# A change to a kernel

A Trainium2 kernel in Tile. Each change is traced through the code before it is run; then its result is given, and at the end why.

## The inputs

From the reference program:

~~~python
kernel_name = 'mk_prb_d2_jaxref_r8_d4d57d'
~~~

The reference program's inputs, by name, type and shape:

~~~text
L0_attn_X: float32 [8, 256, 128]
L0_attn_ln_g: float32 [128]
L0_attn_ln_b: float32 [128]
L0_attn_W_up1: float32 [256, 128]
L0_attn_conv_w: float32 [256, 1, 4]
L0_attn_conv_b: float32 [256]
L0_attn_W_ll: float32 [288, 256]
L0_attn_b_ll: float32 [288]
L0_attn_A_log: float32 [256, 16]
L0_attn_W_up2: float32 [256, 128]
L0_attn_W_down: float32 [128, 256]
L0_attn_b_down: float32 [128]
L0_ffn_Wr: float32 [128, 8]
L0_ffn_W1: float32 [8, 128, 512]
L0_ffn_b1: float32 [8, 512]
L0_ffn_W2: float32 [8, 512, 128]
L0_ffn_b2: float32 [8, 128]
L1_attn_Wq: float32 [8, 16, 16]
L1_attn_Wk: float32 [8, 16, 16]
L1_attn_Wv: float32 [8, 16, 16]
L1_attn_W1: float32 [128, 128]
L1_attn_W2: float32 [128, 128]
L1_attn_gn_w: float32 [128]
L1_attn_gn_b: float32 [128]
L1_ffn_Wr: float32 [128, 16]
L1_ffn_br: float32 [16]
L1_ffn_W1: float32 [16, 128, 512]
L1_ffn_b1: float32 [16, 512]
L1_ffn_W2: float32 [16, 512, 128]
L1_ffn_b2: float32 [16, 128]
~~~

## The kernel

This version passes the check below. Parts that the changes do not touch are left out, as marked.

~~~python
from contextlib import ExitStack
import concourse.bass as bass
import concourse.tile as tile
from concourse import mybir
from concourse.masks import make_identity
from concourse._compat import with_exitstack
F32 = mybir.dt.float32
I32 = mybir.dt.int32
BF16 = mybir.dt.bfloat16
AF = mybir.ActivationFunctionType
ALU = mybir.AluOpType
AX = mybir.AxisListType
PSUM = bass.MemoryType.PSUM
P = 128
NB = 8
L = 256
NT = NB * L
NC = NT // P
DM = 128
D = 256
ND = D // P
N = 16
K = 4
E0 = 8
CAP = 512
NS = CAP // P
LO = 32
HI = CAP // LO
DI = 512
NH = DI // P
E1 = 16
HEADS = 8
HD = DM // HEADS
EPS = 1e-5
BLK = 512
NBLK = NT // BLK
NG = 4
EXP_LN = 6
PADL = L + K - 1
SB = 3
BK = 64
T1 = 2 * NT // P + E1 - 1
ROW1 = DM + 2
WB = DI + NH * DM + NH
EDGES = L // BK - 1
CROW = 32
BCW = CROW + N
FRONT = 11
@with_exitstack
def block_kernel(ctx: ExitStack, tc: tile.TileContext, a: dict, out: bass.AP):
    nc = tc.nc
    def bc(ap, axis, n):
        shape = list(ap.shape)
        shape.insert(axis, n)
        return ap.unsqueeze(axis).to_broadcast(shape)
    const = ctx.enter_context(tc.tile_pool(name="const", bufs=1))
    dram = ctx.enter_context(tc.tile_pool(name="dram", bufs=1, space=bass.MemoryType.DRAM))
    xn_d = dram.tile([NT, DM + E0], F32, name="xn_d")
    acc_d = dram.tile([NT, DM], F32, name="acc_d")
    xs_d = dram.tile([T1 * P, ROW1], F32, name="xs_d")
    C_d = dram.tile([NB, N * L], F32, name="C_d")
    y_d = dram.tile([2 * NT + T1 * P, DM], F32, name="y_d")
    ident = const.tile([P, P], F32, name="ident")
    make_identity(nc, ident)
    ones = const.tile([P, P], F32, name="ones")
    nc.gpsimd.memset(ones, 1.0)
    triu = const.tile([P, P], F32, name="triu")
    nc.gpsimd.affine_select(
        out=triu, in_=ones, compare_op=ALU.is_gt, fill=0.0, base=0,
        pattern=[[1, P]], channel_multiplier=-1,
    )
    eye = const.tile([P, BK], F32, name="eye")
    nc.vector.tensor_reduce(
        eye, ident.rearrange("p (r j) -> p j r", j=BK), AX.X, ALU.add
    )
    step = const.tile([P, BK], F32, name="step")
    nc.vector.tensor_copy(step, eye)
    nc.vector.tensor_sub(step[:, 1:], step[:, 1:], eye[:, 0 : BK - 1])
    less = const.tile([P, BLK // BK], F32, name="less")
    nc.vector.tensor_scalar(less, eye[:, 0 : BLK // BK], -1.0, None, ALU.mult)
    ones_b = const.tile([P, P], BF16, name="ones_b")
    nc.vector.tensor_copy(ones_b, ones)
    triu_b = const.tile([P, P], BF16, name="triu_b")
    nc.vector.tensor_copy(triu_b, triu)
    eps_t = const.tile([P, 1], F32, name="eps_t")
    nc.gpsimd.memset(eps_t, EPS)
    iota_i = const.tile([P, P], I32, name="iota_i")
    nc.gpsimd.iota(iota_i, pattern=[[1, P]], base=0, channel_multiplier=0)
    iota_f = const.tile([P, P], F32, name="iota_f")
    nc.vector.tensor_copy(iota_f, iota_i)
    tok_i = const.tile([P, 2, NC], I32, name="tok_i")
    nc.gpsimd.iota(tok_i[:, 0, :], pattern=[[0, NC]], base=0, channel_multiplier=NC)
    nc.gpsimd.iota(tok_i[:, 1, :], pattern=[[1, NC]], base=0, channel_multiplier=0)
    tok_f = const.tile([P, 2, NC], F32, name="tok_f")
    nc.vector.tensor_copy(tok_f, tok_i)
    runs = const.tile([P, E0, NC], F32, name="runs")
    nc.gpsimd.memset(runs, 1.0)
    nc.gpsimd.memset(runs[:, :, 0:1], 0.0)
    runs1 = const.tile([P, E1, NC], F32, name="runs1")
    nc.gpsimd.memset(runs1, 1.0)
    nc.gpsimd.memset(runs1[:, :, 0:1], 0.0)
    zrow = const.tile([P, DM + 1], F32, name="zrow")
    nc.gpsimd.memset(zrow, 0.0)
    free_i = const.tile([P, T1], I32, name="free_i")
    nc.gpsimd.iota(free_i, pattern=[[P, T1]], base=2 * NT, channel_multiplier=1)
    xs_v = xs_d.rearrange("(t p) d -> p t d", p=P)
    unused = []
    rev_i = const.tile([P, E1], I32, name="rev_i")
    nc.gpsimd.iota(rev_i, pattern=[[-1, E1]], base=E1, channel_multiplier=0)
    rev_f = const.tile([P, E1], F32, name="rev_f")
    nc.vector.tensor_copy(rev_f, rev_i)
    def load(name, shape, src=None, pool=const):
        t = pool.tile(shape, F32, name=name + "_sb")
        tf = t.rearrange("p a b -> p (a b)") if src is not None and len(src.shape) < len(shape) else t
        nc.sync.dma_start(tf, a[name] if src is None else src)
        return t
    mid = ctx.enter_context(tc.tile_pool(name="mid", bufs=1))
    ypr = mid.tile([P, NC, DM], F32, name="ypr")
    def order(i, j):
        tc.add_manual_dep(
            i.ins, j.ins.name,
            mybir.DependencyInfo(mybir.DependencyClass.NoSync, mybir.DependencyReason.DATA),
            reason="order",
        )
    def after_all(i, *groups):
        for g in groups:
            for j in g:
                tc.add_manual_dep(
                    i.ins, j.ins.name,
                    mybir.DependencyInfo(mybir.DependencyClass.Sync, mybir.DependencyReason.DATA),
                    reason="rows by index",
                )
    with ExitStack() as l0:
        ET = mybir.EngineType
        l0.enter_context(tc.manual_schedule(engines={ET.PE, ET.Activation, ET.DVE, ET.Pool}))
        main = l0.enter_context(tc.tile_pool(name="main", bufs=1))
        ps_u = l0.enter_context(tc.tile_pool(name="ps_u", bufs=2, space=PSUM))
        ps_y = l0.enter_context(tc.tile_pool(name="ps_y", bufs=1, space=PSUM))
        ps_m = l0.enter_context(tc.tile_pool(name="ps_m", bufs=2, space=PSUM))
        py = ps_y.tile([P, 2, 2 * L], F32, name="py")
        pyv = py[:, :, 0:L].rearrange("p i (d l) -> p i d l", d=ND)
        tab = py[:, 0, L:]
        def bank(name, shape):
            return ps_m.tile(shape, F32, name=name, tag="m")
        def exp_and_ln():
            nc.scalar.add_instruction(
                mybir.InstLoadActFuncSet(
                    name=nc.get_next_instruction_name(), act_func_set_id=EXP_LN, ins=[], outs=[]
                )
            )
        dg = main.tile([P, ND, N, BK], F32, name="dg")
        sc = main.tile([P, E0, NC], F32, name="sc")
        XnT = main.tile([P, NB, PADL], F32, name="XnT")
        wcv = main.tile([P, K, D], F32, name="wcv")
        An = main.tile([P, ND, N], F32, name="An")
        rA = main.tile([P, ND, N], F32, name="rA")
        def load0(*args):
            return load(*args, pool=main)
        x = main.tile([P, NC, DM], F32, name="x", tag="c8")
        xv = a["x"].rearrange("(c p) d -> p c d", p=P)
        for q in range(4):
            nc.sync.dma_start(x[:, 4 * q : 4 * q + 4, :], xv[:, 4 * q : 4 * q + 4, :])
        alog = load0("alog", [P, ND, N], a["alog"].rearrange("(c p) n -> p c n", p=P))
        wup1 = load0("wup1", [P, D])
        conv_w = main.tile([P, K, D], F32, name="conv_w", tag="Cb", bufs=3)
        nc.sync.dma_start(
            conv_w.rearrange("p k d -> p (k d)"),
            a["conv_w"].rearrange("k d -> (k d)").partition_broadcast(P),
        )
        ln_g = load0("ln_g", [P, 1])
        ln_b = load0("ln_b", [P, 1])
        wr0 = load0("wr0", [P, E0])
        conv_b = load0("conv_b", [P, ND])
        NK = (1 << SB) - 1
        bits = main.tile([P, 30 // SB, NK], I32, name="bits")
        nc.sync.dma_start(
            bits.rearrange("p a b -> p (a b)"),
            a["bits"].rearrange("a b -> (a b)").partition_broadcast(P),
        )
        wup2 = load0("wup2", [P, D])
        wll = load0("wll", [P, ND, D + BCW], a["wll"].rearrange("(c p) e -> p c e", p=P))
        bll_d = load0("bll_d", [P, ND])
        bll_bc = load0("bll_bc", [BCW, 1])
        bdown = load0("bdown", [P, DM], a["bdown"].partition_broadcast(P))
        b1_0 = load0("b1_0", [P, E0, NH])
        wdown = main.tile([P, ND, 2, DM], F32, name="wdown_sb")
        for j in range(2):
            nc.sync.dma_start(
                wdown[j * BK : (j + 1) * BK],
                a["wdown"].rearrange("(c i p) e -> p c i e", p=BK, i=2),
            )
        b2x = load0("b2x", [P, NB, DM])
        st = main.tile([P, NC, 6], F32, name="st")
        mv = main.tile([P, NC, 2], F32, name="mv")
        sd = main.tile([P, NC], F32, name="sd")
        exp_and_ln()
        nc.scalar.activation(An, alog, AF.Exp)
        nc.scalar.activation(sd[:, 0:1], eps_t, AF.Sqrt)
        nc.gpsimd.memset(XnT[:, :, 0 : K - 1], 0.0)
        for c in range(NC):
            if c == 8:
                nc.vector.tensor_scalar(An, An, -1.0, None, ALU.mult)
                nc.vector.reciprocal(rA, An)
            nc.vector.bn_stats(st[:, c, :], x[:, c, :])
            nc.vector.bn_aggr(mv[:, c, :], st[:, c, :])
        nc.scalar.activation(sd, mv[:, :, 1], AF.Sqrt, bias=eps_t)
        for dc in range(ND):
            for n in range(0, N, 8):
                nc.gpsimd.tensor_tensor(
                    dg[:, dc, n : n + 8], bc(eye, 1, 8), bc(rA[:, dc, n : n + 8], 2, BK), ALU.mult
                )
        nc.gpsimd.tensor_tensor(wcv, bc(wup1, 1, K), conv_w, ALU.mult)
        rs = main.tile([P, NC], F32, name="rs")
        nc.vector.reciprocal(rs, sd)
        vi = main.tile([P, NC], F32, name="vi")
        nc.vector.tensor_mul(vi, mv[:, :, 1], rs)
        nc.vector.tensor_mul(vi, vi, rs)
        nc.scalar.activation(vi, vi, AF.Sqrt, bias=eps_t)
        nm = main.tile([P, NC], F32, name="nm")
        nc.vector.scalar_tensor_tensor(nm, mv[:, :, 0], -1.0, rs, ALU.mult, ALU.mult)
        xn = main.tile([P, NC, DM], F32, name="xn", tag="d8")
        xh = main.tile([P, NC, DM], F32, name="xh", tag="a8")
        def normalize(c):
            nc.vector.tensor_scalar(
                xn[:, c, :], x[:, c, :], mv[:, c, 0:1], rs[:, c : c + 1], ALU.subtract, ALU.mult
            )
        normalize(0)
        nc.vector.reciprocal(vi, vi)
        rv = main.tile([P, NC], F32, name="rv")
        nc.vector.tensor_mul(rv, rs, vi)
        nc.vector.tensor_mul(nm, nm, vi)
        xnT = main.tile([P, NT], F32, name="xnT", tag="b8")
        pts = {}
        def transposes(h, lo, src, nm_):
            if lo == 0:
                pts[h, nm_] = ps_u.tile([P, 8, P], F32, name=f"pt_{nm_}{h}", tag="u")
            for j in range(lo, lo + 4):
                nc.tensor.transpose(pts[h, nm_][:, j, :], src[:, 8 * h + j, :], ident)
        for h in range(2):
            for g in range(2):
                q = 2 * h + g
                cols = slice(q * BLK, (q + 1) * BLK)
                for c in range(4 * q, 4 * q + 4):
                    nc.scalar.activation(
                        xh[:, c, :], x[:, c, :], AF.Identity,
                        bias=nm[:, c : c + 1], scale=rv[:, c : c + 1],
                    )
                    if c:
# ... lines 249 to 251 left out
                nc.scalar.activation(
                    XnT[:, 2 * q : 2 * q + 2, K - 1 :],
                    pts[h, "xh"][:, 4 * g : 4 * g + 4, :].rearrange("p (b j) l -> p b (j l)", j=2),
                    AF.Identity, bias=ln_b, scale=ln_g,
                )
                nc.vector.tensor_copy(
                    xnT[:, cols], pts[h, "xn"][:, 4 * g : 4 * g + 4, :].rearrange("p j l -> p (j l)")
                )
        xn_dv = xn_d.rearrange("(p c) d -> p c d", p=P)
        nc.sync.dma_start(xn_dv[:, :, 0:DM], xn)
        xm = {}
        gate, delta, xT, BT, xE = {}, {}, {}, {}, {}
        def front(q):
            cols = slice(q * BLK, (q + 1) * BLK)
            win = slice(2 * q, 2 * q + 2)
            xq = main.tile([P, ND, BLK], F32, name=f"xm{q}", tag="xm", bufs=2)
            gq = main.tile([P, 2, ND, 2, P], F32, name=f"gate{q}", tag="gate", bufs=2)
            xm[q], gate[q] = xq, gq
            for dc in range(ND):
                for h in range(2):
                    pu = bank(f"pu{dc}_{h}_{q}", [P, L])
                    for k in range(K):
                        nc.tensor.matmul(
                            pu, wcv[:, k, dc * P : (dc + 1) * P], XnT[:, 2 * q + h, k : k + L],
                            start=(k == 0), stop=(k == K - 1),
                        )
                    nc.scalar.activation(
                        xq[:, dc, h * L : (h + 1) * L], pu, AF.Silu if q == 0 else AF.Identity,
                        bias=conv_b[:, dc : dc + 1],
                    )
                    yield
            for i in range(2):
                pg = bank(f"pg{i}_{q}", [P, ND, 2, P])
                for dc in range(ND):
                    for j in range(2):
                        nc.tensor.matmul(
                            pg[j * BK : (j + 1) * BK, dc],
                            wup2[:, dc * P + i * BK : dc * P + (i + 1) * BK],
                            XnT[:, win, K - 1 + j * P : K - 1 + (j + 1) * P],
                            start=True, stop=True,
                        )
                if q == 0:
                    nc.scalar.activation(gq[:, i], pg, AF.Silu)
                else:
                    nc.scalar.copy(gq[:, i], pg)
            yield
            if q:
                for f in (
                    xq.rearrange("p d l -> p (d l)"), gq.rearrange("p i d b l -> p (i d b l)")
                ):
                    nc.scalar.activation(f, f, AF.Silu)
            exp_and_ln()
            dq = main.tile([P, ND, BLK], F32, name=f"delta{q}", tag="delta", bufs=2)
            z = main.tile([P, ND, BLK], F32, name=f"z{q}", tag="z")
            w = main.tile([P, ND, BLK], F32, name=f"w{q}", tag="w")
            delta[q] = dq
            for dc in range(ND):
                pd = bank(f"pd{dc}_{q}", [P, BLK])
                for kc in range(ND):
                    nc.tensor.matmul(
                        pd, wll[:, kc, dc * P : (dc + 1) * P], xq[:, kc, :],
                        start=(kc == 0), stop=(kc == ND - 1),
                    )
                nc.scalar.activation(dq[:, dc, :], pd, AF.Relu, bias=bll_d[:, dc : dc + 1])
                nc.scalar.activation(z[:, dc, :], pd, AF.Abs, bias=bll_d[:, dc : dc + 1])
                yield
            nc.scalar.activation(z, z, AF.Exp, scale=-1.0)
            nc.scalar.activation(w, z, AF.Identity, bias=ones[:, 0:1])
            pb = bank(f"pbc{q}", [BCW, BLK])
            for kc in range(ND):
                nc.tensor.matmul(
                    pb, wll[:, kc, D:], xq[:, kc, :], start=(kc == 0), stop=(kc == ND - 1)
                )
            BC = main.tile([BCW, BLK], F32, name=f"BC{q}", tag="BC")
            nc.scalar.activation(BC, pb, AF.Identity, bias=bll_bc)
            CB = main.tile([N, BLK], F32, name=f"CB{q}", tag="CB")
            nc.scalar.copy(CB, BC[CROW:])
            nc.sync.dma_start(
                C_d[2 * q : 2 * q + 2].rearrange("b (n l) -> n b l", l=L),
                BC[CROW:, :].rearrange("n (b l) -> n b l", l=L),
            )
            yield
            nc.vector.tensor_mul(CB, CB, BC[0:N])
            nc.vector.scalar_tensor_tensor(z, w, -1.0, z, ALU.add, ALU.subtract)
            nc.scalar.activation(w, w, AF.Ln)
            BTq = main.tile([P, 8, N + 2], F32, name=f"BT{q}", tag="BT", bufs=2)
            BT[q] = BTq
            pbt = bank(f"pbt{q}", [P, 8, N + 2])
            own = [(slice(0, BK), slice(2, N + 2)), (slice(BK, P), slice(0, N))]
            for rows, at in own:
                for j in range(8):
                    nc.tensor.matmul(
                        pbt[rows, j, at], BC[0:N, j * BK : (j + 1) * BK], ident[0:N, 0:N],
                        start=True, stop=True,
                    )
            for rows, at in own:
                nc.scalar.copy(BTq[rows, :, at], pbt[rows, :, at])
            pe = bank(f"pe{q}", [P, D + N])
            ends = [slice(r * BK, r * BK + BLK // BK) for r in range(2)]
            at = slice(BK - 1, L - BK, BK)
            for kc in range(ND + 1):
                for rows in ends:
                    xw = (xq[:, kc] if kc < ND else BC[0:N])[:, BK - 1 :: BK]
                    nc.tensor.matmul(
                        pe[rows, kc * P : min((kc + 1) * P, D + N)], xw,
                        ident if kc < ND else ident[0:N, 0:N], start=True, stop=True,
                    )
            xe = main.tile([P, D + N], F32, name=f"xe{q}", tag="xe", bufs=2)
            be = main.tile([P, 2, N, EDGES], F32, name=f"be{q}", tag="be", bufs=2)
            for rows in ends:
                nc.scalar.copy(xe[rows], pe[rows])
            for rows in ends:
                nc.gpsimd.tensor_tensor(
                    be[rows],
                    bc(less[rows].rearrange("p (b e) -> p b e", b=2)[:, :, 0:EDGES], 2, N),
                    bc(xe[rows, D:], 1, 2).unsqueeze(3).to_broadcast([BLK // BK, 2, N, EDGES]),
                    ALU.mult,
                )
            xE[q] = xe, be
            for i in range(2):
                px = bank(f"pxT{q}_{i}", [P, 2, D])
                for c in range(2):
                    for kc in range(ND):
                        nc.tensor.transpose(
                            px[:, c, kc * P : (kc + 1) * P],
                            xq[:, kc, (2 * i + c) * P : (2 * i + c + 1) * P], ident,
                        )
                b = 2 * q + i
                xTb = main.tile([P, 2, D], F32, name=f"xT{b}", tag="xT", bufs=3)
                xSb = main.tile([P, 2, D], F32, name=f"xS{b}", tag="xS", bufs=3)
                nc.scalar.copy(xTb, px)
                nc.sync.dma_start(xSb[0:BK], xTb[BK:P])
                nc.sync.dma_start(xSb[BK:P], xTb[0:BK])
                xT[b] = xTb, xSb
                if i == 0:
                    nc.gpsimd.tensor_sub(dq, dq, z)
                    yield
            nc.vector.tensor_add(dq, dq, w)
            complete.add(q)
            yield
            if q == 0:
                pr = bank("prA", [N, D])
                for dc in range(ND):
                    nc.tensor.transpose(pr[:, dc * P : (dc + 1) * P], rA[:, dc, :], ident)
# ... lines 396 to 408 left out
        rAT = main.tile([N, D], F32, name="rAT")
        idx = main.tile([P, E0, NS], I32, name="idx")
        gs = main.tile([P, E0, NS], F32, name="gs")
        GT = main.tile([P, P], F32, name="GT")
# ... lines 413 to 416 left out
        def small(name, dt=F32, **kw):
            return main.tile([P, E0, NC], dt, name=name, **kw)
        def search():
            for i in range(30 // SB):
# ... lines 421 to 423 left out
                ge = main.tile([P, NK, E0, NC], BF16, name=f"ge{i}", tag="ge")
# ... lines 425 to 427 left out
                cp = main.tile([P, NK, E0], BF16, name=f"cp{i}", tag="cp", bufs=2)
# ... lines 429 to 436 left out
                keep = main.tile([P, NK, E0], I32, name=f"keep{i}", tag="keep", bufs=2)
                nc.vector.tensor_scalar(keep, pc, CAP - 0.5, None, ALU.is_ge)
                m = main.tile([P, E0], I32, name=f"m{i}", tag="m", bufs=2)
# ... lines 440 to 444 left out
            def before(v, inc, tag):
                pp = bank(f"pp_{tag}", [P, E0, NC])
                ppf = pp.rearrange("p e c -> p (e c)")
                nc.tensor.matmul(ppf, triu, v.rearrange("p e c -> p (e c)"), start=True, stop=False)
                nc.tensor.matmul(ppf, ones, inc.rearrange("p e c -> p (e c)"), start=False, stop=True)
                return pp
            def runs_before(v, tag):
                inc = small(f"inc_{tag}", tag="inc")
                nc.vector.tensor_tensor_scan(
                    inc.rearrange("p e c -> p (e c)"), runs.rearrange("p e c -> p (e c)"),
                    v.rearrange("p e c -> p (e c)"), 0.0, ALU.mult, ALU.add,
                )
                nc.vector.tensor_sub(inc, inc, v)
                return inc
# ... lines 459 to 463 left out
            cgt = main.tile([P, E0], F32, name="cgt")
# ... lines 465 to 470 left out
            room = main.tile([P, E0], F32, name="room")
# ... lines 472 to 477 left out
            G = main.tile([P, 2, NB, E0], F32, name="G", tag="rr")
# ... lines 479 to 499 left out
        def select(e):
            ol = main.tile([P, NC, LO], BF16, name=f"ol{e}", tag="ol")
# ... lines 502 to 504 left out
            oh = main.tile([P, NC, HI], F32, name=f"oh{e}", tag="oh")
# ... lines 506 to 508 left out
            rr = main.tile([P, NC, 2, HI], BF16, name=f"rr{e}", tag="rr")
# ... lines 510 to 518 left out
            tk = main.tile([P, 2, NS], I32, name=f"tk{e}", tag="tk", bufs=2)
# ... lines 520 to 524 left out
            xg = main.tile([P, NS, DM + E0], F32, name=f"xg{e}", tag="xg", bufs=2)
# ... lines 526 to 536 left out
            if e % 4 == 0:
                XgT[e // 4] = main.tile(
# ... lines 539 to 558 left out
        def experts():
            w12 = {}
            def weights(e):
                w1 = main.tile([P, DI], F32, name=f"w1_{e}", tag="w1", bufs=2)
                nc.sync.dma_start(w1, a["w1_0"][e])
                w2 = main.tile([P, NH, DM], F32, name=f"w2_{e}", tag="w2", bufs=2)
                nc.sync.dma_start(w2, a["w2_0"][e].rearrange("(c p) m -> p c m", p=P))
                w12[e] = w1, w2
            weights(0)
            late = None
            for e in range(E0):
# ... lines 570 to 572 left out
                ht = main.tile([P, NH, CAP], F32, name=f"ht{e}", tag=("c8", "d8")[e % 2])
# ... lines 574 to 592 left out
                for s in range(NS):
# ... lines 594 to 599 left out
                    oc = main.tile([P, DM], F32, name=f"oc{e}_{s}", tag="oc", bufs=4)
# ... lines 601 to 608 left out
        PER = len(units) // NB
        Bd, Cb, pys, U, ab, hh = {}, {}, {}, {}, {}, {}
        def spread_c(b, g):
            t = main.tile([P, NG, L], F32, name=f"Cb{b}_{g}", tag="Cb", bufs=3)
            nc.sync.dma_start(
                t.rearrange("p n l -> p (n l)"),
                C_d[b, g * NG * L : (g + 1) * NG * L].partition_broadcast(P),
            )
            Cb[b, g] = t
        def spread_b(b, g):
            t = main.tile([P, 4, 2, BK], F32, name=f"Bd{b}_{g}", tag="Bd", bufs=3)
            j = 4 * (b % 2)
            engine = nc.gpsimd if 4 * b + g < 6 else nc.vector
            for i in range(2):
                w = slice(2 * i, 2 * i + 2)
                engine.tensor_tensor(
                    t[:, w], step.unsqueeze(1).unsqueeze(1).to_broadcast([P, 2, 2, BK]),
                    bc(BT[b // 2][:, j + 2 * i : j + 2 * i + 2, NG * g + 2 : NG * g + 4], 3, BK),
                    ALU.mult,
                )
            Bd[b, g] = t
        def x_times_b(k):
            b, g, dc = units[k]
            U[k] = ps_u.tile([P, NG, L], F32, name=f"u{k}", tag="u")
            for c in range(2):
                for half in range(2):
                    for r in range(2):
                        rows = slice(r * BK, (r + 1) * BK)
                        t0 = c * P + half * BK
                        nc.tensor.matmul(
                            U[k][:, 2 * r : 2 * r + 2, t0 : t0 + BK],
                            xT[b][r ^ half][rows, c, dc * P : (dc + 1) * P],
                            Bd[b, g][rows, 2 * c + half],
                            start=(c == 0 and half == 0), stop=False,
                        )
            for r in range(2):
                rows = slice(r * BK, r * BK + BLK // BK)
                n = NG * g + 2 * r
                nc.tensor.matmul(
                    U[k][:, 2 * r : 2 * r + 2, BK:L:BK], xE[b // 2][0][rows, dc * P : (dc + 1) * P],
                    xE[b // 2][1][rows, b % 2, n : n + 2, :], start=False, stop=True,
                )
        def decays(k):
            b, g, dc = units[k]
            assert b // 2 in complete
            ab[k] = main.tile([P, NG, L], F32, name=f"ab{k}", tag="ab", bufs=3)
            for n in range(NG):
                nc.scalar.activation(
                    ab[k][:, n, :], delta[b // 2][:, dc, (b % 2) * L : (b % 2 + 1) * L], AF.Exp,
                    scale=An[:, dc, g * NG + n : g * NG + n + 1],
                )
        def steps(k):
            hh[k] = main.tile([P, NG, L], F32, name=f"h{k}", tag="h", bufs=4)
            for n in range(NG):
                i = nc.vector.tensor_tensor_scan(
                    hh[k][:, n, :], U[k][:, n, :], ab[k][:, n, :], 0.0, ALU.add, ALU.mult
                )
            return i
        def times_c(k, w):
            b, g, dc = units[k]
            nc.gpsimd.tensor_mul(hh[k][:, w], hh[k][:, w], Cb[b, g][:, w])
        def sums(k):
            b, g, dc = units[k]
            assert b // 2 in surplus
            for n in range(-1 if g == 0 else 0, NG):
                for i, j in ((0, 0), (1, 1), (0, 1), (1, 0)):
                    rows, cols = slice(i * BK, (i + 1) * BK), slice(j * BK, (j + 1) * BK)
                    if n < 0:
                        w, t0 = eye[rows, :], (b % 2) * L + j * P
                        src = xm[b // 2][rows, dc, t0 : t0 + P]
                    else:
                        w, src = dg[rows, dc, g * NG + n, :], hh[k][rows, n, j * P : (j + 1) * P]
                    nc.tensor.matmul(
                        pyv[cols, i, dc, :], w, src, start=(n < 0 and dc == 0),
                        stop=(k % PER == PER - 1 and n == NG - 1),
                    )
        def gated(b):
            t = gate[b // 2][:, :, :, b % 2, :]
            nc.vector.tensor_mul(t, pyv, t)
        def down(b):
            po = [bank(f"pyo{b}_{j}", [P, DM]) for j in range(2)]
            for d in range(ND):
                for i in range(2):
                    for j in range(2):
                        rows = slice(j * BK, (j + 1) * BK)
                        nc.tensor.matmul(
                            po[j], gate[b // 2][rows, i, d, b % 2, :], wdown[rows, d, i, :],
                            start=(d == 0 and i == 0), stop=False,
                        )
            for j in range(2):
                rows = slice(j * BK, (j + 1) * BK)
                nc.tensor.matmul(po[j], GT[rows, :], b2x[rows, b, :], start=False, stop=True)
            for j in range(2):
                nc.scalar.copy(ypr[:, 2 * b + j, :], po[j])
        pl = bank("pl", [P, NC, E0])
        for c in range(NC):
            nc.tensor.matmul(
                pl[:, c, :], xnT[:, c * P : (c + 1) * P], wr0, start=True, stop=True
            )
        mx = main.tile([P, NC], F32, name="mx")
        nc.vector.tensor_reduce(mx, pl, AX.X, ALU.max)
        ex = main.tile([P, NC, E0], F32, name="ex")
        nc.vector.tensor_tensor(ex, pl, bc(mx, 2, E0), ALU.subtract)
        exp_and_ln()
        nc.scalar.activation(ex, ex, AF.Exp)
        sm = main.tile([P, NC], F32, name="sm")
        nc.vector.tensor_reduce(sm, ex, AX.X, ALU.add)
        nc.vector.reciprocal(sm, sm)
        nc.vector.tensor_mul(ex, ex, bc(sm, 2, E0))
        nc.sync.dma_start(xn_dv[:, :, DM:], ex)
        nc.vector.tensor_copy(sc, ex.rearrange("p c e -> p e c"))
        nc.vector.memset(thr, 0)
        find = search()
        next(find)
        front0 = front(0)
        for i in range(FRONT - 1):
            next(front0)
            if i % 2 and i < 10:
                next(find)
        spread_c(0, 0)
        spread_b(0, 0)
        spread_b(0, 1)
        decays(0)
        x_times_b(0)
        decays(1)
        def base():
            for h in range(4):
                t = x[:, 4 * h : 4 * h + 4, :]
                nc.gpsimd.tensor_add(t, t, xn[:, 4 * h : 4 * h + 4, :])
                yield
                nc.gpsimd.tensor_add(t, t, bc(bdown, 1, 4))
                yield
            acc0.append(nc.sync.dma_start(acc_d.rearrange("(p c) d -> p c d", p=P), x))
        acc0 = []
        running = [front0, find, base()]
        START = {0: front(1), 16: front(2), 32: front(3)}
        SEL0 = None
        parts = 0
        chains, fronts = [], []
        chosen = 0
        PACE = 5
        work = experts()
        for k in range(len(units) + 4):
            if k in START:
                fronts = [START[k]]
                first_unit = k + 16
                running.insert(0, START[k])
            if k < len(units):
                if k >= PER + 2 and (k - 2) % PER == 0:
                    gated((k - 2) // PER - 1)
                b, g, dc = units[k]
                scanned = steps(k)
            downs = PER + 4 <= k < len(units) and (k - 4) % PER == 0
            part = None
            hidden = parts % 5 == 0 and parts // 5 in ready and not downs
            if parts % 5:
                part = next(work, None)
                parts += 1
# ... lines 767 to 777 left out
            if k + 2 < len(units):
                decays(k + 2)
                if dc == 0:
                    spread_c(*units[k + 2][0:2])
            if k + 4 < len(units) and dc == 0:
                spread_b(*units[k + 4][0:2])
            if k < len(units):
                if k >= PER + 4 and (k - 4) % PER == 0:
                    down((k - 4) // PER - 1)
            elif k == len(units) + 1:
                gated(NB - 1)
            elif k == len(units) + 2:
                down(NB - 1)
            for t in list(running):
                if t in chains and part == "hidden":
                    continue
                if t in fronts:
                    late = k + 15 - fronts.count(t) > first_unit
                    if (downs or part == "hidden") and not late:
                        continue
                    fronts.append(t)
                if next(t, 0) == 0:
                    running.remove(t)
                    if t is find:
                        SEL0 = k + 1
            if SEL0 is not None and k >= SEL0 and (k - SEL0) % PACE == 0 and chosen < E0:
                t = select(chosen)
                chains.append(t)
                next(t)
                running.append(t)
                chosen += 1
            if k == 20:
                i = nc.sync.dma_start(xs_v[:, :, 0 : DM + 1], bc(zrow, 1, T1))
                after_all(i, [scanned])
                unused.append(i)
            if k == 40:
                with nc.allow_non_contiguous_dma(reason="one word of each row"):
                    unused.append(
                        nc.sync.dma_start(xs_v[:, :, DM + 1 :], free_i.bitcast(F32).unsqueeze(2))
                    )
        for _ in work:
# ... lines 819 to 824 left out
    main = l1.enter_context(tc.tile_pool(name="main1", bufs=1))
    work = l1.enter_context(tc.tile_pool(name="work1", bufs=2))
    ps_a = l1.enter_context(tc.tile_pool(name="ps_a", bufs=6, space=PSUM))
    ps_r = l1.enter_context(tc.tile_pool(name="ps_r", bufs=2, space=PSUM))
    def bank1(name, shape):
        return ps_a.tile(shape, F32, name=name, tag="a")
    x1 = main.tile([P, NC, DM], F32, name="x1")
    accv = acc_d.rearrange("(p c) d -> p c d", p=P)
    quarter = [slice(4 * q, 4 * q + 4) for q in range(4)]
    for qs in quarter:
        after_all(nc.sync.dma_start(x1[:, qs, :], accv[:, qs, :]), added)
    wr1 = load("wr1", [P, E1])
    br1 = load("br1", [P, E1], a["br1"].partition_broadcast(P))
    wq = [load(f"wq{g}", [P, P]) for g in range(2)]
    wk = [load(f"wk{g}", [P, P]) for g in range(2)]
# ... lines 840 to 847 left out
    vz = [main.tile([P, 4, HEADS, 2 * HD], F32, name=f"vz{i}") for i in range(2)]
    for t in vz:
        nc.gpsimd.memset(t, 0.0)
    xk = main.tile([P, NC, 2, ROW1], F32, name="xk")
    for k in range(2):
        nc.gpsimd.iota(
            xk[:, :, k, DM + 1].bitcast(I32), pattern=[[1, NC]], base=k * NT,
            channel_multiplier=NC,
        )
    xn = xk[:, :, 0, 0:DM]
    st = main.tile([P, NC, 6], F32, name="st1")
    mv = main.tile([P, NC, 2], F32, name="mv1")
    sd = main.tile([P, NC], F32, name="sd1")
    rs = main.tile([P, NC], F32, name="rs1")
    xnT = main.tile([P, NT], F32, name="xn1T")
    pw = bank1("pw", [P, P])
    nc.tensor.matmul(pw, wvT, cen, start=True, stop=True)
    wv = const.tile([P, P], F32, name="wv")
    nc.scalar.copy(wv, pw)
    nc.scalar.activation(sd[:, 0:1], eps_t, AF.Sqrt)
    pl = bank1("pl1", [P, NC, E1])
    def deviation(q):
        qs = quarter[q]
        nc.vector.tensor_add(x1[:, qs, :], x1[:, qs, :], ypr[:, qs, :])
        for c in range(4 * q, 4 * q + 4):
            nc.vector.bn_stats(st[:, c, :], x1[:, c, :])
        for c in range(4 * q, 4 * q + 4):
            nc.vector.bn_aggr(mv[:, c, :], st[:, c, :])
        nc.scalar.activation(sd[:, qs], mv[:, qs, 1], AF.Sqrt, bias=eps_t)
    def normal(q):
        qs = quarter[q]
        nc.vector.reciprocal(rs[:, qs], sd[:, qs])
        pt = bank1(f"pt1_{q}", [P, BLK])
        for c in range(4 * q, 4 * q + 4):
            nc.vector.tensor_scalar(
                xn[:, c, :], x1[:, c, :], mv[:, c, 0:1], rs[:, c : c + 1],
                ALU.subtract, ALU.mult,
            )
        for j in range(4):
            nc.tensor.transpose(pt[:, j * P : (j + 1) * P], xn[:, 4 * q + j, :], ident)
        nc.scalar.copy(xnT[:, q * BLK : (q + 1) * BLK], pt)
    def logits(q):
        for c in range(4 * q, 4 * q + 4):
            nc.tensor.matmul(
                pl[:, c, :], xnT[:, c * P : (c + 1) * P], wr1, start=True, stop=True
            )
    deviation(0)
# ... lines 895 to 902 left out
    decay = main.tile([P, HEADS, 3 * P], F32, name="decay_sb")
    last = nc.vector.tensor_copy(rs[:, 0:1], rs[:, 0:1])
    after_all(nc.sync.dma_start(decay, a["decay"]), [last])
    qk = {}
    def project_qk(q, g):
        for nm, w in (("q", wq[g]), ("k", wk[g])):
            t = main.tile([P, BLK], F32, name=f"{nm}T{g}_{q}", tag=f"{nm}T{g}", bufs=2)
            pq = bank1(f"p{nm}{g}_{q}", [P, BLK])
            nc.tensor.matmul(pq, w, xnT[:, q * BLK : (q + 1) * BLK], start=True, stop=True)
            nc.scalar.copy(t, pq)
            qk[q, nm, g] = t
    def project_v(q):
        pv = bank1(f"pv{q}", [P, 4, DM])
        for j in range(4):
            c = 4 * q + j
            nc.tensor.matmul(pv[:, j, :], xnT[:, c * P : (c + 1) * P], wv, start=True, stop=True)
        for g in range(2):
            nc.scalar.copy(
                vz[q % 2].rearrange("p c (i g) e -> p c i g e", g=2)[:, :, :, g, g * HD : (g + 1) * HD],
                pv.rearrange("p c (i g e) -> p c i g e", g=2, e=HD)[:, :, :, g, :],
            )
    pr = main.tile([P, NC, E1], F32, name="pr")
    nc.vector.tensor_add(pr, pl, bc(br1, 1, NC))
    mx = main.tile([P, NC], F32, name="mx1")
# ... lines 927 to 931 left out
    sm = main.tile([P, NC], F32, name="sm1")
# ... lines 933 to 935 left out
    sg = main.tile([P, NT], F32, name="sg")
# ... lines 937 to 941 left out
    left = main.tile([P, NC, E1], F32, name="left")
    hits = []
    for k in range(2):
# ... lines 945 to 947 left out
        hit = main.tile([P, NC, E1], F32, name=f"hit{k}")
# ... lines 949 to 970 left out
    def decayed(b, g, ps):
        sts = []
        for i in range(4):
            t = work.tile([P, 3 * P], F32, name=f"st{b}_{g}_{i}", tag="st", bufs=8)
            done = nc.vector.tensor_mul(t, ps[i], decay[:, 2 * i + g, :])
            sts.append(t)
        if 4 <= 2 * b + g - 1 + 4 < AHEAD:
            weights(2 * b + g + 3, done)
        return sts
    def values(b, g, sts, pret):
        b0 = (b % 2) * L
        z = vz[(b // 2) % 2]
        for part in range(2):
            for i in range(4):
                cols = slice(part * 2 * P, (part + 2) * P if part == 0 else 3 * P)
                nc.tensor.matmul(
                    pret[32 * i : 32 * i + 32, b0 + part * P : b0 + L],
                    z[:, 2 * (b % 2) + part, 2 * i + g, :], sts[i][:, cols],
                    start=(g == 0 and part == 0), stop=(g == 1 and part == 1),
                )
    def norm(q, pret):
        cols = slice(q * BLK, (q + 1) * BLK)
        sq = work.tile([P, BLK], F32, name=f"sq{q}", tag="sq", bufs=2)
        nc.scalar.activation(sq, pret, AF.Square)
        rt = work.tile([P, BLK], F32, name=f"rt{q}", tag="rt", bufs=2)
# ... lines 996 to 999 left out
        nc.scalar.activation(sq, pvar, AF.Sqrt, bias=eps_t)
# ... lines 1001 to 1016 left out
    mark = main.tile([P, E1, NC], F32, name="mark")
# ... lines 1018 to 1020 left out
    mark_b = main.tile([P, E1, NC], BF16, name="mark_b")
    nc.vector.tensor_copy(mark_b, mark)
    inc = main.tile([P, E1, NC], F32, name="inc1")
# ... lines 1024 to 1027 left out
    last_b = main.tile([P, E1], BF16, name="last_b")
    nc.vector.tensor_copy(last_b, inc[:, :, NC - 1])
    exc_b = main.tile([P, E1, NC], BF16, name="exc_b")
# ... lines 1031 to 1042 left out
    tl_i = main.tile([P, E1], I32, name="tl_i")
    nc.vector.tensor_scalar(tl_i, pn, float(P - 1), None, ALU.add)
    nc.vector.tensor_scalar(tl_i, tl_i, 7, None, ALU.logical_shift_right)
    tl = main.tile([P, E1], F32, name="tl")
    nc.vector.tensor_copy(tl, tl_i)
    end = main.tile([P, E1], F32, name="end")
    nc.vector.tensor_tensor_scan(end, ones[:, 0:E1], tl, 0.0, ALU.mult, ALU.add)
    base = main.tile([P, E1], F32, name="base")
    nc.vector.tensor_sub(base, end, tl)
    place = main.tile([P, E1, NC], F32, name="place")
# ... lines 1053 to 1056 left out
    for k in range(2):
        nc.vector.tensor_mul(hits[k], hits[k], place.rearrange("p e c -> p c e"))
        t = main.tile([P, NC], I32, name=f"pos{k}")
# ... lines 1060 to 1063 left out
    tb = main.tile([P, T1, E1], F32, name="tb")
    nc.vector.tensor_tensor(tb, bc(end, 1, T1), bc(iota_f[:, 0:T1], 2, E1), ALU.is_le)
    bank_f = main.tile([P, T1], F32, name="bank_f")
    nc.vector.tensor_reduce(bank_f, tb, AX.X, ALU.add)
    bank_i = main.tile([P, T1], I32, name="bank_i")
# ... lines 1069 to 1081 left out
    gt1 = main.tile([P, NC, E1], F32, name="gt1")
    nc.vector.tensor_mul(gt1, pr, mark.rearrange("p e c -> p c e"))
    gT = main.tile([E1, NT], F32, name="gT")
    def gate_rows(q):
        pt = bank1(f"pgt{q}", [E1, BLK])
        for j in range(4):
            nc.tensor.transpose(pt[:, j * P : (j + 1) * P], gt1[:, 4 * q + j, :], ident)
        nc.scalar.copy(gT[:, q * BLK : (q + 1) * BLK], pt)
    G = 4
    AHEAD = 12
    xt, ws, xTs, hids = {}, {}, {}, {}
    def rows(g):
        n = min(G, T1 - G * g)
        t = work.tile([P, G, ROW1], F32, name=f"xt{g}", tag="xt", bufs=4)
        after_all(nc.sync.dma_start(t[:, 0:n, :], xs_v[:, G * g : G * g + n, :]), unused, sent)
        xt[g] = t
    def weights(t, after=None):
        w = work.tile([P, WB], F32, name=f"wb{t}", tag="wb", bufs=AHEAD)
        b = nc.sync.value_load(bank_i[0:1, t : t + 1], min_val=0, max_val=E1 - 1)
        i = nc.sync.dma_start(w, a["bank"][bass.ds(b, 1)].rearrange("o p d -> (o p) d"))
        if after is not None:
            after_all(i, [after])
        ws[t] = w
    put = []
    def tile_in(t):
        pt = bank1(f"pxt{t}", [P, P])
        nc.tensor.transpose(pt, xt[t // G][:, t % G, 0:DM], ident)
        xTs[t] = work.tile([P, P], F32, name=f"xT{t}", tag="xT", bufs=3)
        nc.vector.tensor_copy(xTs[t], pt)
    def tile_hidden(t):
# ... lines 1112 to 1117 left out
        hids[t] = work.tile([P, NH, P], F32, name=f"hid{t}", tag="hid", bufs=3)
# ... lines 1119 to 1123 left out
    def tile_out(t):
        w, xr = ws[t], xt[t // G][:, t % G, :]
        py = bank1(f"py1_{t}", [P, DM])
# ... lines 1127 to 1131 left out
        yo = work.tile([P, DM], F32, name=f"yo{t}", tag="yo", bufs=4)
# ... lines 1133 to 1144 left out
    BEFORE = 11
    AT = {11: 3, 12: 10, 13: 18, 14: 26, 15: 34}
    prets = {}
    posts = []
    def advance():
        for p in list(posts):
            if next(p, 0) == 0:
                posts.remove(p)
    def group(i):
        q, j = divmod(i, 4)
        if j == 0:
            prets[q] = ps_r.tile([P, BLK], F32, name=f"pret{q}", tag="r")
# ... lines 1157 to 1168 left out
    waiting = []
    def last_values(i):
        if waiting:
            values(*waiting.pop())
            if i % 4 == 0:
                posts.append(norm(i // 4 - 1, prets[i // 4 - 1]))
                next(posts[-1])
    def tiles(t):
        if t < T1:
            tile_hidden(t)
        if t + 2 < T1:
            tile_in(t + 2)
        if t:
            tile_out(t - 1)
            if t - 1 + AHEAD < T1:
                weights(t - 1 + AHEAD)
            if t % G == 0 and t // G + 3 < -(-T1 // G):
                rows(t // G + 3)
    for i in range(BEFORE):
# ... lines 1188 to 1194 left out
    for t in range(T1 + 1):
        if nxt < 2 * NB and t == AT[nxt]:
            group(nxt)
            nxt += 1
        elif nxt == 2 * NB and t == 38:
            last_values(2 * NB)
        elif nxt == 2 * NB and t > 39:
            advance()
        tiles(t)
# ... lines 1204 to 1207 left out
    for q in range(4):
        y = work.tile([P, WB], F32, name=f"y{q}", tag="wb", bufs=AHEAD)
        y = y[:, 0 : 8 * DM].rearrange("p (k c d) -> p k c d", k=2, c=4)
        for k in range(2):
            after_all(nc.sync.dma_start(y[:, k], yv[:, k, quarter[q], :]), put)
        xq = x1[:, quarter[q], :]
        for k in range(2):
            nc.vector.tensor_add(xq, xq, y[:, k])
        nc.sync.dma_start(ov[:, quarter[q], :], xq)
def _decay():
    import numpy as np
    lin = np.linspace(np.log(1.0 / 512.0), np.log(1.0 / 32.0), HEADS)
    gammas = (1.0 - np.exp(lin)).astype(np.float32).astype(np.float64)
    diff = np.arange(L)[None, :] - np.arange(P)[:, None]
    d = np.where(
        diff[None] >= 0, gammas[:, None, None] ** np.maximum(diff, 0)[None], 0.0
    ).astype(np.float32)
    return np.ascontiguousarray(np.concatenate([d, d[:, :, :P]], axis=2).transpose(1, 0, 2))
def _columns(v, *lead):
    import numpy as np
    v = np.asarray(v)
    v = v.reshape(*v.shape[:-1], -1, P)
    return np.ascontiguousarray(np.moveaxis(v, -1, 0))
def _heads(w, spread):
    import numpy as np
    w = np.asarray(w)
    bd = np.zeros((P, P), w.dtype)
    for h in range(HEADS):
        if spread is None:
            bd[h * HD : (h + 1) * HD, h * HD : (h + 1) * HD] = w[h]
        elif h % 2 == spread:
            c = 32 * (h // 2)
            bd[h * HD : (h + 1) * HD, c : c + HD] = w[h]
    return bd
def _blocks(v):
    import numpy as np
    v = np.asarray(v)
    t = np.zeros((2, NB, E0, NB, DM), v.dtype)
    for b in range(NB):
        t[:, b, :, b, :] = v
    return t.reshape(P, NB, DM)
def _mean():
    import numpy as np
    return np.kron(np.eye(HEADS), np.full((HD, HD), 1.0 / HD)).astype(np.float32)
def _banks(w1, b1, w2):
    import numpy as np
    w1, b1, w2 = np.asarray(w1), np.asarray(b1), np.asarray(w2)
    w2 = w2.reshape(E1, NH, P, DM).transpose(0, 2, 1, 3).reshape(E1, P, NH * DM)
    return np.ascontiguousarray(
        np.concatenate([w1, w2, b1.reshape(E1, NH, P).transpose(0, 2, 1)], axis=2)
    )
def _layout(i):
    import numpy as np
    c = lambda v: np.ascontiguousarray(np.asarray(v))
    t = lambda v: np.ascontiguousarray(np.asarray(v).T)
    wll, bll = np.asarray(i["L0_attn_W_ll"]), np.asarray(i["L0_attn_b_ll"])
    return {
        "x": c(i["L0_attn_X"]).reshape(NT, DM),
        "ln_g": c(i["L0_attn_ln_g"]).reshape(DM, 1),
        "ln_b": c(i["L0_attn_ln_b"]).reshape(DM, 1),
        "wup1": t(i["L0_attn_W_up1"]),
        "wup2": t(i["L0_attn_W_up2"]),
        "conv_w": t(c(i["L0_attn_conv_w"]).reshape(D, K)),
        "bits": np.array(
            [[(k + 1) << (30 - SB * (j + 1)) for k in range((1 << SB) - 1)] for j in range(30 // SB)],
            np.int32,
        ),
        "conv_b": _columns(i["L0_attn_conv_b"]),
        "wll": np.ascontiguousarray(
            np.concatenate([t(wll[: D + N]), np.zeros((D, CROW - N), np.float32), t(wll[D + N :])], 1)
        ),
        "bll_d": _columns(bll[:D]),
        "bll_bc": np.concatenate(
            [bll[D : D + N], np.zeros(CROW - N, np.float32), bll[D + N :]]
        ).reshape(BCW, 1),
        "b2x": _blocks(i["L0_ffn_b2"]),
        "alog": c(i["L0_attn_A_log"]),
# ... lines 1285 to 1298 left out
        "w2a": c(i["L1_attn_W2"]),
        "gn_w": c(i["L1_attn_gn_w"]).reshape(DM, 1),
        "gn_b": c(i["L1_attn_gn_b"]).reshape(DM, 1),
        "decay": _decay(),
        "wr1": c(i["L1_ffn_Wr"]),
        "br1": c(i["L1_ffn_br"]),
        "bank": _banks(i["L1_ffn_W1"], i["L1_ffn_b1"], i["L1_ffn_W2"]),
        "b2_1": c(i["L1_ffn_b2"]),
    }
def kernel(**inputs):
# ... lines 1309 to 1312 left out
    for name, v in _layout(inputs).items():
        arrays[f"in_{name}_dram"] = v
        args[name] = nc.dram_tensor(
            f"in_{name}_dram", v.shape, mybir.dt.from_np(v.dtype), kind="ExternalInput"
        ).ap()
    out = nc.dram_tensor("out_0_dram", (NT, DM), F32, kind="ExternalOutput").ap()
    with tile.TileContext(nc) as tc:
        block_kernel(tc, args, out)
    r = _run(nc, [arrays], core_ids=[0])
    return r.results[0]["out_0_dram"].reshape(NB, L, DM)
~~~

## The check

Each version is built for the chip and then run in the instruction-level simulator with its race detector on. The run must end, and the outputs must be finite and agree with the reference within bounds. A version can fail by a data race, a semaphore race, a deadlock, NaN or inf, wrong values, a read of memory that it has not written, or a refusal by the build. The simulator fills memory that was never written with NaN and refuses most reads of bytes that still belong to an earlier tile. Tile gives a tile its slot at its first write; tiles of one tag take their slots in the order in which the code first writes them, while other ready work may be reordered; a deadlock over slots is found when the kernel is built.

## Change 1, to the kernel above

~~~diff
--- before.py
+++ after.py
@@ -45,7 +45,7 @@
 EDGES = L // BK - 1
 CROW = 32
 BCW = CROW + N
-FRONT = 11
+FRONT = 9
 @with_exitstack
 def block_kernel(ctx: ExitStack, tc: tile.TileContext, a: dict, out: bass.AP):
     nc = tc.nc
@@ -151,7 +151,6 @@
         dg = main.tile([P, ND, N, BK], F32, name="dg")
         sc = main.tile([P, E0, NC], F32, name="sc")
         XnT = main.tile([P, NB, PADL], F32, name="XnT")
-        wcv = main.tile([P, K, D], F32, name="wcv")
         An = main.tile([P, ND, N], F32, name="An")
         rA = main.tile([P, ND, N], F32, name="rA")
         def load0(*args):
@@ -162,11 +161,7 @@
             nc.sync.dma_start(x[:, 4 * q : 4 * q + 4, :], xv[:, 4 * q : 4 * q + 4, :])
         alog = load0("alog", [P, ND, N], a["alog"].rearrange("(c p) n -> p c n", p=P))
         wup1 = load0("wup1", [P, D])
-        conv_w = main.tile([P, K, D], F32, name="conv_w", tag="Cb", bufs=3)
-        nc.sync.dma_start(
-            conv_w.rearrange("p k d -> p (k d)"),
-            a["conv_w"].rearrange("k d -> (k d)").partition_broadcast(P),
-        )
+        conv_w = load0("conv_w", [P, ND, K], a["conv_w"].rearrange("(c p) k -> p c k", p=P))
         ln_g = load0("ln_g", [P, 1])
         ln_b = load0("ln_b", [P, 1])
         wr0 = load0("wr0", [P, E0])
@@ -209,7 +204,6 @@
                 nc.gpsimd.tensor_tensor(
                     dg[:, dc, n : n + 8], bc(eye, 1, 8), bc(rA[:, dc, n : n + 8], 2, BK), ALU.mult
                 )
-        nc.gpsimd.tensor_tensor(wcv, bc(wup1, 1, K), conv_w, ALU.mult)
         rs = main.tile([P, NC], F32, name="rs")
         nc.vector.reciprocal(rs, sd)
         vi = main.tile([P, NC], F32, name="vi")
@@ -268,18 +262,24 @@
             gq = main.tile([P, 2, ND, 2, P], F32, name=f"gate{q}", tag="gate", bufs=2)
             xm[q], gate[q] = xq, gq
             for dc in range(ND):
-                for h in range(2):
-                    pu = bank(f"pu{dc}_{h}_{q}", [P, L])
-                    for k in range(K):
-                        nc.tensor.matmul(
-                            pu, wcv[:, k, dc * P : (dc + 1) * P], XnT[:, 2 * q + h, k : k + L],
-                            start=(k == 0), stop=(k == K - 1),
-                        )
-                    nc.scalar.activation(
-                        xq[:, dc, h * L : (h + 1) * L], pu, AF.Silu if q == 0 else AF.Identity,
-                        bias=conv_b[:, dc : dc + 1],
+                pu = bank(f"pu{dc}_{q}", [P, BLK])
+                nc.tensor.matmul(
+                    pu, wup1[:, dc * P : (dc + 1) * P], XnT[:, win, K - 1 :],
+                    start=True, stop=True,
+                )
+                nc.vector.tensor_scalar(
+                    xq[:, dc, :], pu, conv_w[:, dc, K - 1 :], conv_b[:, dc : dc + 1],
+                    ALU.mult, ALU.add,
+                )
+                to, u = (t.rearrange("p (b l) -> p b l", l=L) for t in (xq[:, dc, :], pu))
+                for j in range(1, K):
+                    nc.vector.scalar_tensor_tensor(
+                        to[:, :, j:], u[:, :, 0 : L - j], conv_w[:, dc, K - 1 - j : K - j],
+                        to[:, :, j:], ALU.mult, ALU.add,
                     )
-                    yield
+                if q == 0:
+                    nc.scalar.activation(xq[:, dc, :], xq[:, dc, :], AF.Silu)
+                yield
             for i in range(2):
                 pg = bank(f"pg{i}_{q}", [P, ND, 2, P])
                 for dc in range(ND):
@@ -723,7 +723,7 @@
         front0 = front(0)
         for i in range(FRONT - 1):
             next(front0)
-            if i % 2 and i < 10:
+            if i in (1, 2, 3, 5, 7):
                 next(find)
         spread_c(0, 0)
         spread_b(0, 0)
@@ -741,7 +741,7 @@
             acc0.append(nc.sync.dma_start(acc_d.rearrange("(p c) d -> p c d", p=P), x))
         acc0 = []
         running = [front0, find, base()]
-        START = {0: front(1), 16: front(2), 32: front(3)}
+        START = {2: front(1), 18: front(2), 34: front(3)}
         SEL0 = None
         parts = 0
         chains, fronts = [], []
@@ -751,7 +751,7 @@
         for k in range(len(units) + 4):
             if k in START:
                 fronts = [START[k]]
-                first_unit = k + 16
+                first_unit = k + 14
                 running.insert(0, START[k])
             if k < len(units):
                 if k >= PER + 2 and (k - 2) % PER == 0:
@@ -792,7 +792,7 @@
                 if t in chains and part == "hidden":
                     continue
                 if t in fronts:
-                    late = k + 15 - fronts.count(t) > first_unit
+                    late = k + FRONT + 4 - fronts.count(t) > first_unit
                     if (downs or part == "hidden") and not late:
                         continue
                     fronts.append(t)
@@ -1267,7 +1267,7 @@
         "ln_b": c(i["L0_attn_ln_b"]).reshape(DM, 1),
         "wup1": t(i["L0_attn_W_up1"]),
         "wup2": t(i["L0_attn_W_up2"]),
-        "conv_w": t(c(i["L0_attn_conv_w"]).reshape(D, K)),
+        "conv_w": c(i["L0_attn_conv_w"]).reshape(D, K),
         "bits": np.array(
             [[(k + 1) << (30 - SB * (j + 1)) for k in range((1 << SB) - 1)] for j in range(30 // SB)],
             np.int32,
~~~

### Trace

**Step 1. The diff by hunk.**
- `FRONT` goes from 11 to 9. It is read by the prologue loop and now by `late`.
- `wcv` goes (4 KiB per partition).
- `conv_w` leaves tag "Cb" and becomes a `[P, ND, K]` tile of 32 bytes.
- The Pool product into `wcv` goes.
- `front`: one bank `pu` of `[P, BLK]` per `dc`, one matmul, four DVE instructions into `xq`, and Silu in place when q is 0. Two yields replace four.
- Prologue: `next(find)` at i in (1, 2, 3, 5, 7).
- `START` keys become 2, 18, 34; `first_unit` becomes k+14; `late` uses `FRONT + 4`.
- Host: `conv_w` is no longer transposed.

**Step 2. Does the new arithmetic equal the old?** Old output l was the sum over k of conv_w[k] times u[l+k-3], with u = wup1ᵀ·XnT and three zero columns in front. New code: the first instruction writes u[l]·conv_w[3] + conv_b. Then j=1 adds `u[:, :, 0:255]` times tap `conv_w[:, dc, 2:3]` to `to[:, :, 1:]`; j=2 uses tap 1; j=3 adds `u[:, :, 0:253]` times tap 0 to `to[:, :, 3:]`. For l=0 only tap 3 remains, which equals the old result, since the pads were zero. The view `"p (b l) -> p b l"` with l=256 keeps the two batches apart, so batch 1 does not take the tail of batch 0. The taps agree.

**Step 3. Host layout and load.** The host array is now (D, K). `rearrange("(c p) k -> p c k")` gives p, c, k with channel c·128+p, the order that `wup1[:, dc * P : (dc + 1) * P]` yields on output partitions, and the order of `_columns` for `conv_b`. In `load`, `len(src.shape) < len(shape)` is 3 < 3, false, so `tf = t` and the shapes match. `alog` is loaded in the same 3-D form. Each `conv_w[:, dc, a:b]` is `[P, 1]`, written by that DMA before the DVE reads it, and Tile tracks the dependence.

**Step 4. Are the operands legal?** The matmul takes `wup1` `[128, 128]` and moving `XnT[:, win, K-1:]`, which is `[128, 2, 256]`, i.e. 512 columns into a 2 KiB bank; that is exactly the limit the Trainium skill's PSUM page gives. `win` is set at the head of `front`. The output is written as `[P, 512]` and the moving operand as `[P, 2, 256]`: equal element counts, different ranks. Would the builder object? The other printed matmuls give both sides the same rank, so no printed line settles it; the hardware form is only a stream of columns.

The DVE instructions have one PSUM input, `u`; the other, `to`, is SBUF, so the skill's limit of one PSUM tensor input per VectorE instruction holds. Pointer scalars are fp32 and share a dtype. Output and in1 are the same addresses element for element, so nothing is overtaken in place. All operands start at partition 0.

**Step 5. PSUM banks.** Tag "m" has two slots of one bank; a `pu` of `[P, BLK]` still fills one. ps_u 4, ps_y 2 and ps_m 2 remain 8. `start=True, stop=True` makes each group a single matmul. All four DVE reads of `pu` come before the yield, so no bank is newly held across a yield. SBUF shrinks.

**Step 6. Do the yields match `FRONT`?** Old: 4 for conv, 1 for pg, 2 for pd, 1 after BC, 1 at i==0, 1 after `complete.add`: 10 = FRONT-1. New: 2+1+2+1+1+1 = 8 = 9-1. After the prologue front 0 is at the same point, `complete` holds 0, and `BT[0]` exists for `spread_b(0, 0)`. `find` gets five prologue calls inside the loop both ways (i = 1, 3, 5, 7, 9 before), so its rate of progress is the same at unit 0.

**Step 7. Do the later fronts arrive in time?** With PER = 8, unit 16 is the first of b=2. `spread_b` for it runs at k=12 and needs `BT[1]`, which is made in call 7 (old call 9). Let m be the calls already made and s = k-k0-m the skips. `fronts` starts with one entry, so count is m+1, and `late` reads k + 13 - (m+1) > k0 + 14, i.e. s > 2. The old rule gave k + 15 - (m+1) > k0 + 16, the same. Hence s is at most 3. Call 7 falls at 2+6+3 = 11 at worst, before 12. `complete.add(1)` in call 8 falls by 12, before `decays(16)` at k=14. Call 9, where the tail follows, falls by 13, the same as old call 11. The margins are unchanged, since two fewer calls are offset by a start two later. Starts 18 and 34 repeat this.

**Step 8. Are slots reused too early, so that DVE waits on something later in its own queue?** DVE is in code order under `manual_schedule`. `xm2` takes the slot of `xm0` in call 1 at k=18 (old 16). The last readers of `xm0` are `sums` with g==0 of b=1, units 8 and 9, well before; `gated(1)` is already emitted at k=18 itself. `gate2` is first written in call 3, at k≥20; `down(1)` runs at k=20 ahead of the running loop, so its reads are emitted first. `delta2` in call 4 falls at 21 or later, after `decays(15)` at 13. `xT` falls at 24 or later, as before. The waits point backward. "Cb" merely loses its first tenant, and `spread_c(0, 0)` finds a free slot.

**Step 9. Same-engine chains and ACT.** The four DVE instructions write and then read `xq`; the skill warns that the DVE drain does not make a same-engine read-after-write safe, and here Tile records the dependence on overlapping tile accesses and adds the waits. For q==0, Silu waits for the DVE writes. For q>0, the unchanged `if q:` loop applies Silu to all of `xq`, so it is applied once either way. `exp_and_ln()` still follows before Exp and Ln.

**Step 10. Left-out readers.** Parts of `front`, `search` and `experts` are not printed; no printed line still reads `wcv`, and the visible removals are complete.

**Step 11. Weighing.** No fault was found. The riskiest new access is the accumulation into `to[:, :, j:]` from PSUM `u`, closed by the per-batch view and the tap index `K - 1 - j`. What remains open is the rank difference in the `pu` matmul. The forecast is that the version passes.

Verdict before the run: it passes the check (chance of passing: 87 in 100).

### Result

The version passed the check. It also gave the right result on a Trainium2 chip.

## Why change 1 passed

A near version deadlocked:

~~~text
DeadlockException: Deadlock detected!
Tile w2_2_1900 (needed by I-1901, InstDMACopy from kernel.py::565) is waiting for a slot of tag 'w2' of pool 'main' (bufs=2); all of that tag's slots are held by w2_0_1486, w2_1_1490.
Tile w1_3_2280 (needed by I-2281, InstDMACopy from kernel.py::563) is waiting for a slot of tag 'w1' of pool 'main' (bufs=2); all of that tag's slots are held by w1_1_1488, w1_2_1898.
Tile gate2_1579 (needed by I-1711, InstTensorCopy from kernel.py::296) is waiting for a slot of tag 'gate' of pool 'main' (bufs=2); all of that tag's slots are held by gate0_350, gate1_575.
[cut]
~~~

From that version to this one:

~~~diff
--- before.py
+++ after.py
@@ -742,5 +742,5 @@
         acc0 = []
         running = [front0, find, base()]
-        START = {0: front(1), 16: front(2), 32: front(3)}
+        START = {2: front(1), 18: front(2), 34: front(3)}
         SEL0 = None
         parts = 0
@@ -752,5 +752,5 @@
             if k in START:
                 fronts = [START[k]]
-                first_unit = k + 16
+                first_unit = k + 14
                 running.insert(0, START[k])
             if k < len(units):
~~~

The easiest place to break is the gate slot. Tag "gate" has `bufs=2`, so `gate2` takes the slot of `gate0`, whose last readers are the matmuls of `down(1)`, emitted at k=20 ahead of the running loop. The conv now yields twice instead of four times, so the gate copies move from a front's call 5 to its call 3.

Here `START = {2: front(1), 18: front(2), 34: front(3)}` puts call 3 of `front(2)` at k=21 at the earliest (at k=20 `downs` is true and the front is not late, so it is skipped), after `down(1)` in code order. The same holds for `gate3` and `down(3)` at 36.

The near version differs only in the two hunks. With key 16, call 3 can come at k=18, before `down(1)`. ACT, Pool, DVE and PE keep code order under `manual_schedule`, so `nc.scalar.copy(gq[:, i], pg)` waits for a read that later work on ACT must let through. The message says this: `gate2_1579`, needed by an InstTensorCopy, waits while gate0 and gate1 hold both slots. The w1 and w2 lines are likely followers; the message is cut. In the kernel before the change, four conv calls put the gate copy at 20 or later.

`first_unit = k + 14` keeps the lateness bound at s > 2; with 16 it would be s > 4. The rule comes from the code and the message.

The trace in hindsight. Step 8 decided it: call 3 "at k≥20" with `down(1)` emitted first, which is the line the near version lacks. Step 7 carries the other bound; recounted, both rules give s > 2, call 7 by 11 and call 8 by 12.

The pass settles step 4's doubt about a `[P, 512]` output against a `[P, 2, 256]` moving operand, and step 9's reliance on the ordering of the DVE chain; the chip run was right too. Step 10 rested on left-out lines, and step 8's placing of the last `xm0` readers depends on where `sums` is called, which is not printed.

To carry over. When a change shortens a generator that is interleaved with a fixed per-engine order, recount at which trip each first write to a rotating tag falls against the last read of the slot's old tile, for the earliest as well as the latest trip.
